# A change to a kernel

A Trainium2 kernel in Tile. Each change is traced through the code before it is run; then its result is given, and at the end why.

## The inputs

From the reference program:

~~~python
kernel_name = 'mk_decoder_postln_d1_seqx_r4_22a964'
~~~

The reference program's inputs, by name, type and shape:

~~~text
x: float32 [32, 256, 256]
ctx_1024: float32 [32, 120, 256]
L0_attn_latent_w: float32 [256, 72]
L0_attn_latent_b: float32 [72]
L0_attn_Wd_w: float32 [16, 256, 72]
L0_attn_Wd_b: float32 [16, 72]
L0_attn_out_w: float32 [1152, 256]
L0_attn_out_b: float32 [256]
L0_xattn_Wq: float32 [256, 16, 64]
L0_xattn_Wk: float32 [256, 16, 64]
L0_xattn_Wv: float32 [256, 16, 64]
L0_xattn_Wo: float32 [16, 64, 256]
L0_ffn_gate_w: float32 [16, 256]
L0_ffn_Wg: float32 [16, 512, 256]
L0_ffn_Wu: float32 [16, 512, 256]
L0_ffn_Wd: float32 [16, 256, 512]
L0_ffn_Ws_g: float32 [512, 256]
L0_ffn_Ws_u: float32 [512, 256]
L0_ffn_Ws_d: float32 [256, 512]
~~~

## The kernel

This version passes the check below. Parts that the changes do not touch are left out, as marked.

~~~python
from contextlib import ExitStack
import concourse.bass as bass
import concourse.tile as tile
from concourse import mybir
from concourse._compat import with_exitstack
from concourse.masks import make_identity
F32 = mybir.dt.float32
AF = mybir.ActivationFunctionType
ALU = mybir.AluOpType
AX = mybir.AxisListType
PSUM = bass.MemoryType.PSUM
P = 128
NEG = -1.0e30
EPS = 1e-5
@with_exitstack
def decoder_kernel(
    ctx: ExitStack,
    tc: tile.TileContext,
    x: bass.AP,
    ctxT: bass.AP,
    latent_w: bass.AP,
    latent_b: bass.AP,
# ... lines 23 to 38 left out
):
    nc = tc.nc
    B, T, C = x.shape
    S2 = ctxT.shape[2]
    L = latent_w.shape[1]
    H = wd_w.shape[1] // L
    DH = wq.shape[1] // H
    E, _, F = wg.shape
    CAP = int(T * 2.0 / E)
    TC = T // P
    DC = C // P
    FC = F // P
    HG = 4
    NG = H // HG
    ZC = H * L // P
    QC = H * DH // P
    HB = min(16, B)
    BG = P // E
    BQ = P // CAP
    NBK = HB // BQ
    SBK = BG // BQ
    XW = C + E
    LM = 64
    LR = L - LM
    KB = 32
    RB = P // KB
    QW = P // BQ
    QSCALE = 1.0 / float(C // H) ** 0.5
    XSCALE = float(DH) ** -0.5
    assert TC == 2 and DC == 2 and B % HB == 0 and HB % BG == 0
    assert LR * NG == 32 and HG == 4 and DH == 64 and ZC == H * LM // P + 1 and QC == 2 * HG
    assert CAP == 32 and BG * E == P and BG % BQ == 0 and HB * CAP <= 512 and NBK == 4
    const = ctx.enter_context(tc.tile_pool(name="const", bufs=1))
    dram = ctx.enter_context(tc.tile_pool(name="dram", bufs=1, space=bass.MemoryType.DRAM))
    keep = ctx.enter_context(tc.tile_pool(name="keep", bufs=1))
    ps = ctx.enter_context(tc.tile_pool(name="ps", bufs=2, space=PSUM))
    ident = const.tile([P, P], F32, name="ident")
    make_identity(nc, ident)
    mask = const.tile([P, 3 * P], F32, name="mask")
# ... lines 78 to 87 left out
    for r in range(RB):
        rows = slice(r * KB, (r + 1) * KB)
        own = mask[rows, 2 * P :]
        if r:
            nc.gpsimd.memset(own[:, 0 : r * KB], NEG)
        nc.gpsimd.tensor_copy(own[:, rows], mask[rows, rows])
    rows_i = const.tile([P, 1], mybir.dt.int32, name="rows_i")
    nc.gpsimd.iota(rows_i, pattern=[[0, 1]], base=0, channel_multiplier=1)
# ... lines 96 to 98 left out
    row0 = const.tile([P, 1], F32, name="row0")
    nc.vector.tensor_copy(row0, rows_i)
    nc.vector.tensor_scalar(row0, row0, float(T), None, ALU.mult)
    mhalf = const.tile([P, TC], F32, name="mhalf")
    nc.gpsimd.memset(mhalf, -0.5)
    warm = const.tile([P, 1], F32, name="warm")
    cold = ps.tile([P, 512], F32, tag="l", bufs=2, name="cold")
    def warm_up(n):
        for _ in range(n):
            nc.tensor.matmul(cold[:, 0:P], ident, ident, start=True, stop=True)
    BUFS = {"l": 2, "r": 6}
    def bank(tag, shape, name):
        n = 1
        for s in shape[1:]:
            n *= s
        t = ps.tile([P, 512], F32, tag=tag, bufs=BUFS[tag], name=name)[: shape[0], :n]
        if len(shape) == 3:
            t = t.rearrange("p (a b) -> p a b", a=shape[1])
        return t
    def urgent():
        return tc.high_priority(offset=600)
    def moments(pool, r, name):
        n = r.shape[1]
        mv = pool.tile([P, n, 2], F32, tag="mv", bufs=2, name=f"mv_{name}")
        rstd = pool.tile([P, n], F32, tag="rstd", bufs=2, name=f"rstd_{name}")
        with urgent():
            st = pool.tile([P, n, 6], F32, tag="st", bufs=2, name=f"st_{name}")
# ... lines 126 to 132 left out
    def normalised(dst, r, mv, rstd):
        with urgent():
            for t in range(r.shape[1]):
                nc.vector.tensor_scalar(
                    dst[:, t, :],
                    r[:, t, :],
                    mv[:, t, 0:1],
                    rstd[:, t : t + 1],
                    ALU.subtract,
                    ALU.mult,
                )
    def layernorm(pool, dst, r, name):
        normalised(dst, r, *moments(pool, r, name))
    def transposed(dst, src, name):
        turned = bank("r", [P, DC, T], name)
        for d in range(DC):
            for t in range(TC):
                nc.tensor.transpose(
                    turned[:, d, t * P : (t + 1) * P], src[t][:, d * P : (d + 1) * P], ident
                )
        with urgent():
            nc.vector.tensor_copy(dst, turned)
    def project(acc, pairs):
        n = len(pairs)
        for i, (lhsT, rhs) in enumerate(pairs):
            nc.tensor.matmul(acc, lhsT, rhs, start=(i == 0), stop=(i == n - 1))
    scs = [keep.tile([P, TC, BG, E], F32, name=f"sc_{g}") for g in range(B // BG)]
    offs = [keep.tile([P, SBK, E], mybir.dt.int32, name=f"offs_{g}") for g in range(B // BG)]
    xrows = [dram.tile([BQ * T, XW], F32, tag=f"rows{k}", name=f"rows_{k}") for k in range(B // BQ)]
    acc = [dram.tile([BQ * T, C], F32, tag=f"acc{k}", name=f"acc_{k}") for k in range(B // BQ)]
    x2ts = [dram.tile([P, DC, 2, T], F32, tag=f"x2t{k}", name=f"x2t_{k}") for k in range(B // 2)]
    def block_rows(s):
        return slice((s % BQ) * T, (s % BQ + 1) * T)
    cross_pools = ExitStack()
    cw = cross_pools.enter_context(tc.tile_pool(name="cw", bufs=1))
    ap = cross_pools.enter_context(tc.tile_pool(name="ca", bufs=2))
    score_pools = ExitStack()
    kp = score_pools.enter_context(tc.tile_pool(name="kw", bufs=1, side="right"))
    self_pools = ExitStack()
    wp = self_pools.enter_context(tc.tile_pool(name="sw", bufs=1))
    sp = self_pools.enter_context(tc.tile_pool(name="sa", bufs=2))
    LW = LM + HG * LR
    lat_sb = kp.tile([P, DC, LW], F32, name="lat_sb")
    latb = wp.tile([LW, 1], F32, name="latb")
    outb = wp.tile([P, C], F32, name="outb")
    wd_sb = kp.tile([P, DC, H * L], F32, name="wd_sb")
    wdb_sb = wp.tile([L, H], F32, name="wdb_sb")
    wdbs = wp.tile([P, ZC], F32, name="wdbs")
    ow_sb = wp.tile([P, ZC, C], F32, name="ow_sb")
    wq_sb = cw.tile([P, DC, H * DH], F32, name="wq_sb")
    wk_sb = kp.tile([P, DC, H * DH], F32, name="wk_sb")
    wv_sb = kp.tile([P, DC, H * DH], F32, name="wv_sb")
    wo_sb = cw.tile([P, QC, C], F32, name="wo_sb")
    gw_sb = cw.tile([P, DC, QW], F32, name="gw_sb")
    kr = kp.tile([P, NG, T], F32, name="kr")
    nc.gpsimd.memset(kr, 0.0)
    nc.gpsimd.memset(gw_sb, 0.0)
    xsms = [[cw.tile([P, HG, P], F32, name=f"xsm_{o}_{k}") for k in range(2)] for o in range(2)]
# ... lines 191 to 195 left out
    def first_weights():
# ... lines 197 to 199 left out
        by_part = wd_w.rearrange("(c p) n -> p c n", p=P)
        for part in (slice(0, HG * L), slice(HG * L, H * L)):
            nc.sync.dma_start(out=raw[:, :, part], in_=by_part[:, :, part])
        nc.scalar.dma_start(out=latb[0:L], in_=latent_b.unsqueeze(1))
        for j in range(1, HG):
            nc.scalar.dma_start(
                out=latb[LM + j * LR : LM + (j + 1) * LR], in_=latent_b[LM:].unsqueeze(1)
            )
        nc.scalar.dma_start(out=wdb_sb, in_=wd_b)
        nc.scalar.activation(warm, mhalf[:, 0:1], AF.Exp)
        by_column = wd_b[LM:, :].rearrange("l (g j o) -> j (l g) o", j=HG, o=1)
        for j in range(HG):
            nc.sync.dma_start(
                out=wdbs[j * 32 : (j + 1) * 32, ZC - 1 : ZC], in_=by_column[j]
            )
        nc.vector.tensor_copy(
            lat_sb[:, :, L:].rearrange("p c (j l) -> p c j l", l=LR),
            lat_sb[:, :, LM:L].unsqueeze(2).to_broadcast([P, DC, HG - 1, LR]),
        )
        load(1)
        nc.sync.dma_start(out=outb, in_=out_b.partition_broadcast(P))
    def pack(copy, g):
        at = slice(2 * g * P, 2 * (g + 1) * P)
        copy(
            wd_sb[:, :, at].rearrange("p c (h l) -> p c h l", l=LM),
            by_head[:, :, g * HG : (g + 1) * HG, 0:LM],
        )
    def order_first():
        for odd in range(2):
            nc.vector.tensor_scalar(
                wdbs[odd * LM : (odd + 1) * LM, 0 : H // 2],
                wdb_sb[0:LM, :].rearrange("l (c two) -> l c two", two=2)[:, :, odd],
                QSCALE,
                None,
                ALU.mult,
            )
        pack(nc.vector.tensor_copy, 0)
    def order_others():
        nc.vector.tensor_scalar(
            wdbs[:, ZC - 1 : ZC], wdbs[:, ZC - 1 : ZC], QSCALE, None, ALU.mult
        )
        for d in range(DC):
            nc.vector.tensor_copy(
                wd_sb[:, d, H * LM :].rearrange("p (j l g) -> p j l g", j=HG, l=LR),
                by_head[:, d, :, LM:].rearrange("p (g j) l -> p j l g", j=HG),
            )
        for g in range(1, NG):
            pack(nc.gpsimd.tensor_copy, g)
    def load_weights(pairs):
        for t, w in pairs:
            nc.sync.dma_start(out=t, in_=w.rearrange("(c p) n -> p c n", p=P))
    def out_weights(part):
        by_pair = out_w.rearrange("(c two l) d -> two l c d", two=2, l=L)
        nc.sync.dma_start(
            out=ow_sb[part * LM : (part + 1) * LM, 0 : ZC - 1, :], in_=by_pair[part, 0:LM]
        )
        for h in range(part * H // 2, (part + 1) * H // 2):
            lo = h * LR
            nc.sync.dma_start(
                out=ow_sb[lo : lo + LR, ZC - 1, :], in_=out_w[h * L + LM : (h + 1) * L, :]
            )
    states = [{} for _ in range(B)]
    pairs = [{} for _ in range(B // 2)]
    def load(s):
        st = states[s]
        st["nm"] = f"{s}"
        st["x"] = sp.tile([P, TC, C], F32, tag="x", bufs=3, name=f"x_{s}")
        nc.sync.dma_start(out=st["x"], in_=x[s].rearrange("(t p) d -> p t d", p=P))
        st["xb"] = sp.tile([P, C], F32, tag="xb", bufs=1, name=f"xb_{s}")
        for r in range(RB):
            t0 = T - (r + 1) * KB
            nc.sync.dma_start(out=st["xb"][r * KB : (r + 1) * KB, :], in_=x[s, t0 : t0 + KB, :])
    def load_context(m):
        pairs[m] = {"c": ap.tile([P, DC, 2, S2], F32, tag="c", bufs=2, name=f"c_{m}")}
        both_rows = ctxT[2 * m : 2 * m + 2].rearrange("s (c p) k -> p c s k", p=P)
        for c in range(DC):
            nc.sync.dma_start(out=pairs[m]["c"][:, c], in_=both_rows[:, c])
    def turn_x(s):
        st = states[s]
        st["xT"] = sp.tile([P, DC, T], F32, tag="xT", name=f"xT_{st['nm']}")
        transposed(st["xT"], (st["x"][:, 0, :], st["xb"]), f"pxT_{st['nm']}")
    def add_bias(s):
        st = states[s]
        for t in range(TC):
            nc.gpsimd.tensor_tensor(st["x"][:, t, :], st["x"][:, t, :], outb, ALU.add)
    def keys(s):
        st = states[s]
        pk = bank("r", [LW, T], f"pk_{st['nm']}")
        project(pk, [(lat_sb[:, c, :], st["xT"][:, c, :]) for c in range(DC)])
        st["kT"] = sp.tile([LW, T], F32, tag="kT", name=f"kT_{st['nm']}")
        st["kD"] = sp.tile([P, T], F32, tag="kD", name=f"kD_{st['nm']}")
        with urgent():
            nc.scalar.activation(st["kT"], pk, AF.Identity, bias=latb)
            nc.vector.tensor_scalar(st["kD"][LM:], pk[0:LM], latb[0:LM], None, ALU.add)
    def place_keys(s):
        for g in range(NG):
            nc.sync.dma_start(out=kr[g::NG, g, :], in_=states[s]["kT"][LM:, :])
    def values(s):
        st = states[s]
        pv = bank("r", [P, TC, L], f"pv_{st['nm']}")
        for t in range(TC):
            nc.tensor.transpose(
                pv[:, t, :], st["kT"][0:L, t * P : (t + 1) * P], ident[:L, :L]
            )
        v = sp.tile([P, TC, L], F32, tag="v", bufs=1, name=f"v_{st['nm']}")
        with urgent():
            nc.vector.tensor_copy(v, pv)
        st["v"] = dram.tile([P, TC, L], F32, tag="vd", bufs=2, name=f"vd_{st['nm']}")
        nc.sync.dma_start(out=st["v"], in_=v)
    def place_values(s):
        vals = states[s]["vals"] = sp.tile([P, RB, TC, L], F32, tag="vals", name=f"vals_{s}")
        by_block = states[s]["v"].rearrange("(b i) t l -> i b (t l)", i=KB)
        for r in range(RB):
            nc.sync.dma_start(
                out=vals[r * KB : (r + 1) * KB].rearrange("i b t l -> i b (t l)"),
                in_=by_block,
            )
    def query_rest(s):
        st = states[s]
        pq = bank("r", [P, T], f"pq8_{st['nm']}")
        w0 = (ZC - 1) * P
        project(pq, [(wd_sb[:, d, w0 : w0 + P], st["xT"][:, d, :]) for d in range(DC)])
        st["q8"] = sp.tile([P, T], F32, tag="q8", name=f"q8_{st['nm']}")
        with urgent():
            nc.scalar.activation(
                st["q8"], pq, AF.Identity, bias=wdbs[:, ZC - 1 : ZC], scale=QSCALE
            )
    def queries(s, g):
        st = states[s]
        q = sp.tile([P, 2, T], F32, tag="qT", bufs=2, name=f"qT_{st['nm']}_{g}")
        st["qT", g] = q
        c0 = 2 * g
        pq = bank("r", [P, 2, T], f"pq_{st['nm']}_{g}")
        for a in range(2):
            w0 = (c0 + a) * P
            project(
                pq[:, a, :],
                [(wd_sb[:, d, w0 : w0 + P], st["xT"][:, d, :]) for d in range(DC)],
            )
        with urgent():
            for a in range(2):
                nc.scalar.activation(
                    q[:, a, :],
                    pq[:, a, :],
                    AF.Identity,
                    bias=wdbs[:, c0 + a : c0 + a + 1],
                    scale=QSCALE,
                )
    SEG = (slice(0, P), slice(P, 3 * P))
    def scores(s, g):
        st = states[s]
        nm = f"{st['nm']}_{g}"
        pS = [bank("r", [P, 3 * P], f"pS_{nm}_{j}") for j in range(HG)]
        wide = range(TC - 1, -1, -1)
        for t in wide:
            for j in range(HG):
                rows = slice(j * 32, (j + 1) * 32)
                nc.tensor.matmul(
                    pS[j][:, SEG[t]],
                    st["q8"][rows, t * P : (t + 1) * P],
                    kr[rows, g, 0 : (t + 1) * P],
                    start=(t == TC - 1),
                    stop=False,
                )
        for a in range(2):
            for t in wide:
                for odd in range(2):
                    rows = slice(odd * LM, (odd + 1) * LM)
                    k = st["kD"] if odd else st["kT"]
                    nc.tensor.matmul(
                        pS[2 * a + odd][:, SEG[t]],
                        st["qT", g][rows, a, t * P : (t + 1) * P],
                        k[rows, 0 : (t + 1) * P],
                        start=False,
                        stop=(t == 0),
                    )
        sm = sp.tile([P, HG, 3 * P], F32, tag="sm", bufs=2, name=f"sm_{nm}")
        for j in range(HG):
            nc.vector.tensor_tensor(sm[:, j, :], pS[j], mask, ALU.add)
        st["sm", g] = sm
    def peaks(src, n, nm):
        nmax = ap.tile([P, n], F32, tag="nmax", bufs=8, name=f"nmax_{nm}")
        nc.vector.tensor_reduce(nmax, src, AX.X, ALU.max, negate=True)
        return nmax
    def exponentials(dst, src, nmax, nm):
        n = src.shape[1]
        rs = ap.tile([P, n, 1], F32, tag="rs", bufs=8, name=f"rs_{nm}")
        for a in range(n):
            nc.scalar.activation(
                dst[:, a, :],
                src[:, a, :],
                AF.Exp,
                bias=nmax[:, a : a + 1],
                accum_out=rs[:, a, :],
            )
        return rs
    def divide(dst, rs):
        nc.vector.reciprocal(rs, rs)
        nc.gpsimd.tensor_tensor(dst, dst, rs.to_broadcast(list(dst.shape)), ALU.mult)
    def peak(s, g):
        st = states[s]
        for t in range(TC):
            st["max", g, t] = peaks(st["sm", g][:, :, SEG[t]], HG, f"{st['nm']}_{g}_{t}")
    def ex(s, g, t):
        st = states[s]
        block = st["sm", g][:, :, SEG[t]]
        st["rs", g, t] = exponentials(block, block, st["max", g, t], f"{st['nm']}_{g}_{t}")
    def over(s, g, t):
        st = states[s]
        divide(st["sm", g][:, :, SEG[t]], st["rs", g, t])
    def weights(s, g):
        peak(s, g)
        for t in range(TC):
            ex(s, g, t)
            over(s, g, t)
    HH = H // 2
    def turn(s, g, t):
        st = states[s]
        k = g % 2
        if k == 0:
            st["d", t] = sp.tile(
                [P, (t + 1) * RB, HH, KB], F32, tag=f"d{t}", bufs=1, name=f"d_{s}_{g}_{t}"
            )
        nc.vector.transpose(
            st["d", t][:, :, k * HG : (k + 1) * HG, :].rearrange("p b h i -> p h b i"),
            st["sm", g][:, :, SEG[t]].rearrange("p h (b i) -> p h b i", i=KB),
        )
    def turns(s, g):
        for t in range(TC):
            turn(s, g, t)
    def keys_of(r):
        first = [(0, b, (b, 0)) for b in range(r + 1)]
        second = [(1, b, (b, 0)) for b in range(RB)]
        return first + second + [(1, RB + b, (b, 1)) for b in range(r, RB)]
    def weigh(s, half):
        st = states[s]
        pzs = [bank("r", [L, TC, HH * KB], f"pz_{st['nm']}_{half}_{r}") for r in range(RB)]
        steps = [keys_of(r) for r in range(RB)]
        for i in range(len(steps[0])):
            for r in range(RB):
                t, b, at = steps[r][i]
                rows = slice(r * KB, (r + 1) * KB)
                nc.tensor.matmul(
                    pzs[r][:, t, :],
                    st["vals"][rows, at[0], at[1], :],
                    st["d", t][rows, b].rearrange("p h i -> p (h i)"),
                    start=(i == 0),
                    stop=(i == len(steps[0]) - 1),
                )
        z = sp.tile([L, HH, T], F32, tag="z", bufs=1, name=f"z_{st['nm']}_{half}")
        blocks_of = z.rearrange("p h (b i) -> p b h i", i=KB)
        for r in range(RB):
            dst = blocks_of[:, r : 2 * RB - r : 2 * RB - 1 - 2 * r, :, :]
            src = pzs[r].rearrange("p t (h i) -> p t h i", i=KB)
            with urgent():
                if r % 2:
                    nc.vector.tensor_copy(dst, src)
                else:
                    nc.scalar.copy(dst, src)
        if half == 0:
            st["zT"] = sp.tile([P, ZC, T], F32, tag="zT", bufs=1, name=f"zT_{st['nm']}")
        rest = dram.tile([HH, LR, T], F32, tag=f"rest{half}", bufs=2, name=f"rest_{s}_{half}")
        nc.sync.dma_start(out=rest.rearrange("h l q -> l h q"), in_=z[LM:, :, :])
        for odd in range(2):
            nc.sync.dma_start(
                out=st["zT"][odd * LM : (odd + 1) * LM, half * HG : (half + 1) * HG, :],
                in_=z[0:LM, odd::2, :],
            )
        nc.sync.dma_start(
            out=st["zT"][half * LM : (half + 1) * LM, ZC - 1, :],
            in_=rest.rearrange("h l q -> (h l) q"),
        )
    def latent_out(s):
        st = states[s]
        po = bank("r", [P, TC, C], f"po_{st['nm']}")
        for t in range(TC):
            project(
                po[:, t, :],
                [(st["zT"][:, c, t * P : (t + 1) * P], ow_sb[:, c, :]) for c in range(ZC)],
            )
        r1 = ap.tile([P, TC, C], F32, tag="r", bufs=1, name=f"r1_{st['nm']}")
        with urgent():
            nc.vector.tensor_tensor(r1, po, st["x"], ALU.add)
        st["r1"] = r1
    def moments_x1(s):
        st = states[s]
        st["m1"] = moments(ap, st["r1"], f"1_{st['nm']}")
    def norm_x1(s):
        st = states[s]
        st["x1"] = ap.tile([P, TC, C], F32, tag="x1", name=f"x1_{st['nm']}")
        normalised(st["x1"], st["r1"], *st["m1"])
    def turn_x1(s):
        st = states[s]
        st["x1T"] = ap.tile([P, DC, T], F32, tag="xnT", bufs=1, name=f"x1T_{st['nm']}")
        transposed(st["x1T"], [st["x1"][:, t, :] for t in range(TC)], f"px1T_{st['nm']}")
    def cross_keys(m, n, chunks=(0, 2)):
        pair = pairs[m]
        if 0 in chunks:
            pair["kxT", 4 * n] = ap.tile(
                [P, 4, 2, S2], F32, tag=f"kxT{n}", bufs=1, name=f"kxT_{m}_{n}"
            )
        kxT = pair["kxT", 4 * n]
        for c in chunks:
            pkx = bank("r", [P, 2, 2 * S2], f"pkx_{m}_{n}_{c}")
            for a in range(2):
                w0 = (4 * n + c + a) * P
                project(
                    pkx[:, a, :],
                    [
                        (
                            wk_sb[:, d, w0 : w0 + P],
                            pair["c"][:, d].rearrange("p s k -> p (s k)"),
                        )
                        for d in range(DC)
                    ],
                )
            with urgent():
                nc.scalar.copy(kxT[:, c : c + 2].rearrange("p a s k -> p a (s k)"), pkx)
    def cross_values(s, n):
        st = states[s]
        c = pairs[s // 2]["c"][:, :, s % 2, :]
        if n == 0:
            st["vx"] = ap.tile([S2, H, DH], F32, tag="vx", bufs=2, name=f"vx_{st['nm']}")
# ... lines 523 to 532 left out
    def cross_queries(s, c0, c):
        st = states[s]
        if c == 0:
            st["qxT", c0] = ap.tile([P, HG, T], F32, tag="qxT", name=f"qxT_{st['nm']}_{c0}")
        pqx = bank("r", [P, 2, T], f"pqx_{st['nm']}_{c0 + c}")
        for a in range(2):
            w0 = (c0 + c + a) * P
            project(
                pqx[:, a, :],
                [(wq_sb[:, d, w0 : w0 + P], st["x1T"][:, d, :]) for d in range(DC)],
            )
        with urgent():
            nc.scalar.mul(st["qxT", c0][:, c : c + 2, :], pqx, XSCALE)
    def cross_scores(s, c0, t):
        st = states[s]
        nm = f"{st['nm']}_{c0}_{t}"
        pLs = [bank("l", [P, HG, S2], f"pL_{nm}_{odd}") for odd in range(2)]
        for j in range(HG):
            for odd in range(2):
                rows = slice(odd * DH, (odd + 1) * DH)
                nc.tensor.matmul(
                    pLs[odd][:, j, :],
                    st["qxT", c0][rows, j, t * P : (t + 1) * P],
                    pairs[s // 2]["kxT", c0][rows, j, s % 2, :],
                    start=True,
                    stop=True,
                )
        st["pL", c0, t] = pLs
    def cross_peak(s, c0, t):
        st = states[s]
        for odd in range(2):
            st["xmax", odd] = peaks(
                st["pL", c0, t][odd], HG, f"x{st['nm']}_{c0}_{t}_{odd}"
            )
    def cross_ex(s, c0, t, odd):
        st = states[s]
        nm = f"x{st['nm']}_{c0}_{t}_{odd}"
        sm = xsms[odd][t]
        st["xrs", odd] = exponentials(sm[:, :, 0:S2], st["pL", c0, t][odd], st["xmax", odd], nm)
        st["xsm", c0, t, odd] = sm
    def cross_over(s, c0, t, odd):
        st = states[s]
        divide(st["xsm", c0, t, odd][:, :, 0:S2], st["xrs", odd])
    def cross_weights(s, c0, t):
        cross_peak(s, c0, t)
        for odd in range(2):
            cross_ex(s, c0, t, odd)
            cross_over(s, c0, t, odd)
    def by_keys(s, c0, t):
        st = states[s]
        if ("xpt", c0) not in st:
            st["xpt", c0] = ap.tile(
                [P, TC * RB, 2 * HG, KB], F32, tag="xpt", bufs=1, name=f"xpt_{st['nm']}_{c0}"
            )
        return st["xpt", c0][:, t * RB : (t + 1) * RB, :, :]
    def cross_turn(s, c0, t, odd):
        st = states[s]
# ... lines 590 to 592 left out
        for j in range(HG):
            nc.tensor.transpose(pT[:, j, :], st["xsm", c0, t, odd][:, j, 0:S2], ident)
        src = pT.rearrange("p h (r i) -> p r h i", i=KB)
        with urgent():
            if odd:
                nc.scalar.copy(dst, src)
            else:
                nc.vector.tensor_copy(dst, src)
    def cross_spread(s, c0, t, odd):
        st = states[s]
        nm = f"{st['nm']}_{c0}_{t}"
        if odd == 0:
            st["xb"] = ap.tile([P, RB, 2 * HG, KB], F32, tag="xblk", bufs=1, name=f"xb_{nm}")
# ... lines 606 to 612 left out
        blocks_of = dram.tile([P, RB * n], F32, tag="xblk", bufs=4, name=f"xd_{nm}")
# ... lines 614 to 618 left out
    def cross_weigh(s, c0):
        st = states[s]
        if c0 == 0:
            st["cxT"] = ap.tile([P, QC, T], F32, tag="cxT", bufs=1, name=f"cxT_{st['nm']}")
        for j0 in range(0, HG, 2):
            pc = bank("r", [P, 2, T], f"pc_{st['nm']}_{c0}_{j0}")
            for a in range(2):
                for odd in range(2):
                    nc.tensor.matmul(
                        pc[odd * DH : (odd + 1) * DH, a, :],
                        st["vx"][:, 2 * (c0 + j0 + a) + odd, :],
                        st["xpt", c0][0:S2, :, odd * HG + j0 + a, :],
                        start=True,
                        stop=True,
                    )
            dst = st["cxT"][:, c0 + j0 : c0 + j0 + 2, :]
            with urgent():
                if j0:
                    nc.scalar.copy(dst, pc)
                else:
                    nc.vector.tensor_copy(dst, pc)
    def cross_out(s):
        st = states[s]
        po2 = bank("r", [P, TC, C], f"po2_{st['nm']}")
        for t in range(TC):
            project(
                po2[:, t, :],
                [(st["cxT"][:, c, t * P : (t + 1) * P], wo_sb[:, c, :]) for c in range(QC)],
            )
        r2 = ap.tile([P, TC, C], F32, tag="r", bufs=1, name=f"r2_{st['nm']}")
        with urgent():
            nc.vector.tensor_tensor(r2, po2, st["x1"], ALU.add)
        st["r2"] = r2
    def moments_x2(s):
        st = states[s]
        st["m2"] = moments(ap, st["r2"], f"2_{st['nm']}")
    def norm_x2(s):
        st = states[s]
        st["x2"] = ap.tile([P, TC, C], F32, tag="x2", bufs=1, name=f"x2_{st['nm']}")
        normalised(st["x2"], st["r2"], *st["m2"])
    def store_x2(s):
        st = states[s]
        rows = xrows[s // BQ][block_rows(s), 0:C]
        nc.sync.dma_start(out=rows.rearrange("(t p) d -> p t d", p=P), in_=st["x2"])
        sums = acc[s // BQ][block_rows(s), :]
        nc.sync.dma_start(out=sums.rearrange("(t p) d -> p t d", p=P), in_=st["x2"])
    def turn_x2(s):
        st = states[s]
        b, i = divmod(s, BQ)
        if i == 0:
            blocks[b] = ap.tile([P, DC, BQ, T], F32, tag="x2T", bufs=1, name=f"x2T_{b}")
        x2T = blocks[b][:, :, i, :]
        transposed(x2T, [st["x2"][:, t, :] for t in range(TC)], f"px2T_{st['nm']}")
        nc.sync.dma_start(out=x2ts[s // 2][:, :, s % 2, :], in_=x2T)
        states[s] = {}
    def route(b):
        pg = bank("r", [P, T], f"pg_{b}")
        for d in range(DC):
            for i in range(BQ):
                nc.tensor.matmul(
                    pg[i * QW : (i + 1) * QW, :],
                    gw_sb[:, d, :],
# ... lines 681 to 684 left out
        gT = ap.tile([P, T], F32, tag="gT", bufs=1, name=f"gT_{b}")
# ... lines 686 to 688 left out
    def score(b):
        pg = bank("r", [P, TC * BQ, QW], f"pgT_{b}")
        gT = blocks.pop(b)
        for t in range(TC):
            nc.tensor.transpose(
                pg[:, t * BQ : (t + 1) * BQ, :].rearrange("p i e -> p (i e)"),
                gT[:, t * P : (t + 1) * P],
                ident,
            )
        n = TC * BQ
        logits = pg[:, :, 0:E]
        gmax = ap.tile([P, n], F32, tag="gmax", bufs=1, name=f"gmax_{b}")
        ge = ap.tile([P, n, E], F32, tag="gexp", bufs=1, name=f"gexp_{b}")
        gsum = ap.tile([P, n, 1], F32, tag="gsum", bufs=1, name=f"gsum_{b}")
        nc.vector.tensor_reduce(gmax, logits, AX.X, ALU.max, negate=True)
        nc.vector.tensor_tensor(
            ge, logits, gmax.unsqueeze(2).to_broadcast([P, n, E]), ALU.add
        )
        nc.scalar.activation(ge, ge, AF.Exp)
        nc.vector.tensor_reduce(gsum.rearrange("p n o -> p (n o)"), ge, AX.X, ALU.add)
        nc.vector.reciprocal(gsum, gsum)
        g, i0 = b // SBK, b % SBK * BQ
        for t in range(TC):
            sc = scs[g][:, t, i0 : i0 + BQ, :]
            half = slice(t * BQ, (t + 1) * BQ)
            nc.vector.tensor_tensor(
                sc, ge[:, half, :], gsum[:, half, :].to_broadcast([P, BQ, E]), ALU.mult
            )
            rows = xrows[b][:, C:].rearrange("(i t p) e -> t p i e", t=TC, p=P)
            nc.sync.dma_start(out=rows[t], in_=sc)
    def select(g):
        sc = scs[g]
        pst = bank("r", [P, T], f"pst_{g}")
        for t in range(TC):
            nc.tensor.transpose(
                pst[:, t * P : (t + 1) * P], sc[:, t].rearrange("p b e -> p (b e)"), ident
            )
        left = ap.tile([P, T], F32, tag="left", bufs=1, name=f"left_{g}")
        with urgent():
            nc.vector.tensor_copy(left, pst)
        idx = ap.tile([P, CAP], mybir.dt.uint32, tag="idx", bufs=1, name=f"idx_{g}")
        ats[g] = left, idx
    def choose(g, k):
        left, idx = ats[g]
        best = ap.tile([P, 8], F32, tag="best", name=f"best_{g}_{k}")
        nc.vector.max(best, left)
        nc.vector.max_index(idx[:, k * 8 : (k + 1) * 8], best, left)
        if k < CAP // 8 - 1:
            nc.vector.match_replace(out=left, in_to_replace=best, in_values=left, imm_value=-1.0)
            return
        at = ap.tile([P, CAP], F32, tag="at", bufs=2, name=f"at_{g}")
        nc.vector.tensor_copy(at, idx)
        nc.vector.tensor_scalar(at, at, row0, None, ALU.add)
        ats[g] = at
    def place(g):
        pat = bank("r", [CAP, BG, E], f"pat_{g}")
        nc.tensor.transpose(pat.rearrange("c b e -> c (b e)"), ats.pop(g), ident)
        for q in range(BQ):
            for k in range(SBK):
                nc.vector.tensor_copy(
                    offs[g][q * CAP : (q + 1) * CAP, k, :], pat[:, k * BQ + q, :]
                )
    ats = {}
    blocks = {}
    def run(step, s, *args):
        if 0 <= s < B:
            step(s, *args)
    def routed(n):
        return 3 <= n < B and (n - 2) % BQ == 0
    def both(step, s, *args):
        for odd in range(2):
            run(step, s, *args, odd)
    def select_or_place(n):
        if n - 3 >= BG and (n - 3) % BG == 0:
            place((n - 3) // BG - 1)
        if n - 3 >= 0 and (n - 2) % BG == 0:
            select((n - 3) // BG)
    def first_round():
        scores(0, 0)
        queries(0, 1)
        turn_x(1)
        queries(0, 2)
        keys(1)
        weights(0, 0)
        scores(0, 1)
        query_rest(1)
        cross_keys(0, 0)
        turns(0, 0)
        weights(0, 1)
        out_weights(0)
        scores(0, 2)
        queries(0, 3)
        turns(0, 1)
        weights(0, 2)
        load_weights([(wv_sb, wv)])
        out_weights(1)
        queries(1, 0)
        cross_keys(0, 1)
        weigh(0, 0)
        scores(0, 3)
        turns(0, 2)
        place_keys(1)
        add_bias(0)
        add_bias(1)
        values(1)
        weights(0, 3)
        place_values(1)
        load_weights([(wq_sb, wq), (wo_sb, wo), (gw_sb[:, :, 0:E], gate_w)])
        turns(0, 3)
    def first_half(n):
        odd = n % 2 and n > 1
        run(load, n + 1)
        scores(n, 0)
        run(cross_scores, n - 2, 4, 0)
        run(moments_x2, n - 3)
        run(cross_values, n - 1, 0)
        peak(n, 0)
        if n == 1:
            queries(1, 1)
        run(norm_x2, n - 3)
        run(store_x2, n - 3)
        ex(n, 0, 0)
        run(cross_peak, n - 2, 4, 0)
        if n != 1:
            queries(n, 1)
        over(n, 0, 0)
        if odd:
            run(cross_values, n - 1, 1)
        ex(n, 0, 1)
        if odd:
            cross_keys(n // 2, 0, (0,))
        over(n, 0, 1)
        run(turn_x2, n - 3)
        run(cross_ex, n - 2, 4, 0, 0)
        run(cross_over, n - 2, 4, 0, 0)
        weigh(n - 1, 1)
        if routed(n):
            route((n - 3) // BQ)
        turn(n, 0, 0)
        run(cross_weigh, n - 2, 0)
        run(cross_ex, n - 2, 4, 0, 1)
        run(cross_over, n - 2, 4, 0, 1)
        best_of(n, 0)
        scores(n, 1)
        run(cross_scores, n - 2, 4, 1)
        peak(n, 1)
        ex(n, 1, 0)
        ex(n, 1, 1)
        run(cross_peak, n - 2, 4, 1)
        over(n, 1, 0)
        turn(n, 0, 1)
        over(n, 1, 1)
        run(cross_ex, n - 2, 4, 1, 0)
        run(cross_ex, n - 2, 4, 1, 1)
        turn(n, 1, 0)
        both(cross_spread, n - 2, 4, 0)
        run(cross_over, n - 2, 4, 1, 0)
        latent_out(n - 1)
        moments_x1(n - 1)
        run(cross_over, n - 2, 4, 1, 1)
        run(turn_x, n + 1)
        queries(n, 2)
        if odd:
            cross_keys(n // 2, 0, (2,))
        else:
            run(cross_values, n - 1, 1)
        norm_x1(n - 1)
        turn_x1(n - 1)
        run(keys, n + 1)
        if routed(n):
            score((n - 3) // BQ)
        if n % 2 == 0 and 2 <= n < B - 2:
            load_context(n // 2 + 1)
        turn(n, 1, 1)
        cross_queries(n - 1, 0, 0)
        both(cross_spread, n - 2, 4, 1)
        cross_queries(n - 1, 0, 2)
        best_of(n, 1)
    def second_half(n):
        odd = n % 2 and n > 1
        scores(n, 2)
        cross_scores(n - 1, 0, 0)
        cross_queries(n - 1, 4, 0)
        peak(n, 2)
        ex(n, 2, 0)
        cross_peak(n - 1, 0, 0)
        over(n, 2, 0)
        cross_queries(n - 1, 4, 2)
        ex(n, 2, 1)
        if odd:
            cross_keys(n // 2, 1, (0,))
        queries(n, 3)
        over(n, 2, 1)
        run(add_bias, n + 1)
        cross_ex(n - 1, 0, 0, 0)
        cross_over(n - 1, 0, 0, 0)
        cross_ex(n - 1, 0, 0, 1)
        best_of(n, 2)
        weigh(n, 0)
        cross_over(n - 1, 0, 0, 1)
        turn(n, 2, 0)
        run(cross_weigh, n - 2, 4)
        turn(n, 2, 1)
        scores(n, 3)
        cross_scores(n - 1, 0, 1)
        run(queries, n + 1, 0)
        peak(n, 3)
        ex(n, 3, 0)
        run(place_keys, n + 1)
        both(cross_spread, n - 1, 0, 0)
        cross_peak(n - 1, 0, 1)
        run(query_rest, n + 1)
        over(n, 3, 0)
        ex(n, 3, 1)
        if odd:
            cross_keys(n // 2, 1, (2,))
        run(values, n + 1)
        run(place_values, n + 1)
        over(n, 3, 1)
        cross_ex(n - 1, 0, 1, 0)
        turn(n, 3, 0)
        cross_over(n - 1, 0, 1, 0)
        cross_ex(n - 1, 0, 1, 1)
        best_of(n, 3)
        turn(n, 3, 1)
        cross_over(n - 1, 0, 1, 1)
        both(cross_spread, n - 1, 0, 1)
        run(cross_out, n - 2)
        select_or_place(n)
    def best_of(n, k):
        if n - 3 >= BG and (n - 3) % BG == 0:
            choose((n - 3) // BG - 1, k)
    last = B - 1
    def last_scores():
        scores(last, 2)
        cross_scores(last - 1, 0, 0)
        cross_queries(last - 1, 4, 0)
        weights(last, 2)
        cross_queries(last - 1, 4, 2)
        cross_keys(last // 2, 1)
        queries(last, 3)
        cross_weights(last - 1, 0, 0)
        cross_values(last, 0)
        weigh(last, 0)
        cross_weigh(last - 2, 4)
        scores(last, 3)
        cross_scores(last - 1, 0, 1)
        turns(last, 2)
        weights(last, 3)
        both(cross_turn, last - 1, 0, 0)
        cross_weights(last - 1, 0, 1)
        cross_values(last, 1)
    def last_weights():
        fill(1)
        turns(last, 3)
        finish_cross(last - 2)
        cross_scores(last - 1, 4, 0)
        both(cross_turn, last - 1, 0, 1)
        cross_weights(last - 1, 4, 0)
        fill(1)
        weigh(last, 1)
        cross_weigh(last - 1, 0)
        turn_x2(last - 2)
        latent_out(last)
        moments_x1(last)
        norm_x1(last)
    def finish_cross(s):
        cross_out(s)
        moments_x2(s)
        norm_x2(s)
        store_x2(s)
    every = {getattr(mybir.EngineType, n) for n in ("PE", "SP", "DVE", "Activation", "Pool")}
    with tc.manual_schedule(engines=every):
        warm_up(5)
        load(0)
        first_weights()
        turn_x(0)
        order_first()
        warm_up(3)
        keys(0)
        queries(0, 0)
        place_keys(0)
        order_others()
        query_rest(0)
        load_weights([(wk_sb, wk)])
        load_context(0)
        values(0)
        place_values(0)
        load_context(1)
    by_hand = {mybir.EngineType.PE, mybir.EngineType.Activation}
    with tc.manual_schedule(engines={*by_hand, mybir.EngineType.SP}):
        first_round()
    with tc.manual_schedule(engines={*by_hand, mybir.EngineType.DVE, mybir.EngineType.Pool}):
        for n in range(1, last):
            first_half(n)
            second_half(n)
        first_half(last)
    with tc.manual_schedule(engines=by_hand):
        last_scores()
    score_pools.close()
    expert_pools = ExitStack()
    ep = expert_pools.enter_context(tc.tile_pool(name="fe", bufs=2, side="right"))
    cols = HB * CAP
    assert cols == 2 * T
    class Expert:
        def __init__(self, part, e):
            self.e = e
            self.nm = f"{part}_{e}"
            self.blocks = range(part * NBK, (part + 1) * NBK)
        def rows(self, b):
            at = offs[b // SBK][:, b % SBK, self.e : self.e + 1]
            return bass.IndirectOffsetOnAxis(ap=at, axis=0)
        def load(self):
            e = self.e
            self.wg = ep.tile([P, DC, F], F32, tag="wg", name=f"wg_{self.nm}")
            nc.sync.dma_start(out=self.wg, in_=wg[e].rearrange("(c p) f -> p c f", p=P))
            self.wu = ep.tile([P, DC, F], F32, tag="wu", name=f"wu_{self.nm}")
            nc.sync.dma_start(out=self.wu, in_=wu[e].rearrange("(c p) f -> p c f", p=P))
        def gather(self):
            self.xe = ep.tile([P, NBK, XW], F32, tag="xe", bufs=3, name=f"xe_{self.nm}")
            for k, b in enumerate(self.blocks):
                nc.gpsimd.indirect_dma_start(
                    out=self.xe[:, k, :], out_offset=None, in_=xrows[b], in_offset=self.rows(b)
                )
        def load_down(self):
            self.wd = fp.tile([P, FC, C], F32, tag="wd", name=f"wd_{self.nm}")
            nc.sync.dma_start(out=self.wd, in_=wd[self.e].rearrange("(c p) d -> p c d", p=P))
        def turn(self):
            self.xT = fp.tile([P, DC, cols], F32, tag="xeT", bufs=3, name=f"xeT_{self.nm}")
            for d in range(DC):
                px = bank("r", [P, cols], f"px_{self.nm}_{d}")
                for k in range(NBK):
                    nc.tensor.transpose(
                        px[:, k * P : (k + 1) * P], self.xe[:, k, d * P : (d + 1) * P], ident
                    )
                with urgent():
                    if d % 2:
                        nc.scalar.copy(self.xT[:, d, :], px)
                    else:
                        nc.vector.tensor_copy(self.xT[:, d, :], px)
        def begin(self):
            pass
        def down(self, k0):
            k0 *= 2
            eo = fp.tile([P, 2, C], F32, tag="eo", bufs=4, name=f"eo_{self.nm}_{k0}")
            pd = bank("r", [P, 2, C], f"pd_{self.nm}_{k0}")
            for k in range(2):
                tok = slice((k0 + k) * P, (k0 + k + 1) * P)
                project(pd[:, k, :], [(self.hT[:, j, tok], self.wd[:, j, :]) for j in range(FC)])
            for k in range(2):
                score = self.xe[:, k0 + k, C + self.e : C + self.e + 1]
                if k % 2:
                    nc.scalar.activation(eo[:, k, :], pd[:, k, :], AF.Copy, scale=score)
                else:
                    nc.vector.tensor_scalar(eo[:, k, :], pd[:, k, :], score, None, ALU.mult)
            for k in range(2):
                b = self.blocks[k0 + k]
                nc.gpsimd.indirect_dma_start(
                    out=acc[b],
                    out_offset=self.rows(b),
                    in_=eo[:, k, :],
                    in_offset=None,
                    compute_op=ALU.add,
                )
    class Shared:
        def __init__(self, pair):
            self.pair = pair
            self.nm = f"s{pair}"
        def load(self):
            if self.pair == 0:
                nc.sync.dma_start(out=wsg_sb, in_=ws_g.rearrange("(c p) f -> p c f", p=P))
                nc.sync.dma_start(out=wsu_sb, in_=ws_u.rearrange("(c p) f -> p c f", p=P))
            self.wg, self.wu, self.wd = wsg_sb, wsu_sb, wsd_sb
        def gather(self):
            self.xT = fp.tile([P, DC, cols], F32, tag="xeT", bufs=3, name=f"fx2T_{self.nm}")
            nc.sync.dma_start(out=self.xT, in_=x2ts[self.pair].rearrange("p c i t -> p c (i t)"))
        def load_down(self):
            if self.pair == 0:
                nc.sync.dma_start(out=wsd_sb, in_=ws_d.rearrange("(c p) d -> p c d", p=P))
        def turn(self):
            pass
        def begin(self):
            self.backs = []
            for s in (2 * self.pair, 2 * self.pair + 1):
                back = fp.tile([P, TC, C], F32, tag="back", bufs=4, name=f"back_{s}")
                rows = acc[s // BQ][block_rows(s), :]
                nc.sync.dma_start(out=back, in_=rows.rearrange("(t p) d -> p t d", p=P))
                self.backs.append(back)
        def down(self, i):
            s = 2 * self.pair + i
            back = self.backs[i]
            rows = out[s].rearrange("(t p) d -> p t d", p=P)
            parts = [slice(0, TC)] if s < B - 1 else [slice(t, t + 1) for t in range(TC)]
            for part in parts:
                tokens = range(part.start, part.stop)
                po = bank("r", [P, len(tokens), C], f"pfo_{s}_{part.start}")
                for k, t in enumerate(tokens):
                    tok = slice(i * T + t * P, i * T + (t + 1) * P)
                    project(
                        po[:, k, :], [(self.hT[:, j, tok], self.wd[:, j, :]) for j in range(FC)]
                    )
                half = back[:, part, :]
                nc.vector.tensor_tensor(half, po, half, ALU.add)
                layernorm(fp, half, half, f"3_{s}_{part.start}")
                nc.sync.dma_start(out=rows[:, part, :], in_=half)
    def gated(unit):
        unit.hT = fp.tile([P, FC, cols], F32, tag="hT", bufs=1, name=f"hT_{unit.nm}")
        for j in range(FC):
            f = slice(j * P, (j + 1) * P)
            pg = bank("r", [P, cols], f"pg_{unit.nm}_{j}")
            project(pg, [(unit.wg[:, d, f], unit.xT[:, d, :]) for d in range(DC)])
# ... lines 1100 to 1102 left out
            gl = fp.tile([P, cols], F32, tag="gl", name=f"gl_{unit.nm}_{j}")
# ... lines 1104 to 1106 left out
    def feed_forward():
        units = []
        for part in range(B // HB):
            units += [Expert(part, e) for e in range(E)]
            units += [Shared(pair) for pair in range(part * HB // 2, (part + 1) * HB // 2)]
        for unit in units[0:2]:
            unit.load()
# ... lines 1114 to 1120 left out
        yield
        for u, unit in enumerate(units):
            unit.begin()
            yield from gated(unit)
# ... lines 1125 to 1135 left out
    def fill(stretches):
        for _ in range(stretches):
            next(work)
# ... lines 1139 to 1143 left out
    fw = expert_pools.enter_context(tc.tile_pool(name="fw", bufs=1))
    fp = expert_pools.enter_context(tc.tile_pool(name="fp", bufs=2))
    wsg_sb = fw.tile([P, DC, F], F32, name="wsg_sb")
    wsu_sb = fw.tile([P, DC, F], F32, name="wsu_sb")
    wsd_sb = fw.tile([P, FC, C], F32, name="wsd_sb")
    with tc.manual_schedule(engines=pinned):
# ... lines 1150 to 1155 left out
        fill(1)
        cross_queries(last, 0, 0)
        cross_queries(last, 0, 2)
        cross_queries(last, 4, 0)
        cross_queries(last, 4, 2)
        cross_scores(last, 0, 0)
        cross_weights(last, 0, 0)
# ... lines 1163 to 1203 left out
def kernel(**inputs):
# ... lines 1205 to 1210 left out
    C = a["x"].shape[2]
# ... lines 1212 to 1231 left out
    }
    nc = _bacc.Bacc("TRN2", target_bir_lowering=False, num_devices=1)
    arrays, args = {}, []
    for name, v in laid_out.items():
        v = _np.ascontiguousarray(v)
        arrays[f"in_{name}_dram"] = v
        args.append(
            nc.dram_tensor(
# ... lines 1240 to 1242 left out
    args.append(
        nc.dram_tensor("out_0_dram", a["x"].shape, _mybir.dt.float32, kind="ExternalOutput").ap()
# ... lines 1245 to 1250 left out
~~~

## The check

Each version is built for the chip and then run in the instruction-level simulator with its race detector on. The run must end, and the outputs must be finite and agree with the reference within bounds. A version can fail by a data race, a semaphore race, a deadlock, NaN or inf, wrong values, a read of memory that it has not written, or a refusal by the build. The simulator fills memory that was never written with NaN and refuses most reads of bytes that still belong to an earlier tile. Tile gives a tile its slot at its first write; tiles of one tag take their slots in the order in which the code first writes them, while other ready work may be reordered; a deadlock over slots is found when the kernel is built. The race detector takes semaphore waits and drains, with what follows from them, as order. Queue order serves between TensorE's matmuls and transposes, except in the row-tile case below; on another engine it does not order a compute instruction's write after an earlier compute instruction's read, whatever the distance. It also counts as data races, when nothing orders them, two engines on one PSUM bank and 32-partition quadrant, reads included; two matmuls from different row tiles of one tiling mode into one bank and quadrant; and two Pool instructions in which different Q7 cores both read or both write the same 16 partitions, the cores being counted from each operand's start partition. A wait on an engine's compute instruction covers its earlier compute instructions. Most reads of SBUF or PSUM bytes last written under another tensor's name are refused, padding included.

## Change 1, to the kernel above

~~~diff
--- before.py
+++ after.py
@@ -346,33 +346,37 @@
                     scale=QSCALE,
                 )
     SEG = (slice(0, P), slice(P, 3 * P))
-    def scores(s, g):
+    def scores(s, g, halves_first=False):
         st = states[s]
         nm = f"{st['nm']}_{g}"
         pS = [bank("r", [P, 3 * P], f"pS_{nm}_{j}") for j in range(HG)]
         wide = range(TC - 1, -1, -1)
-        for t in wide:
-            for j in range(HG):
-                rows = slice(j * 32, (j + 1) * 32)
-                nc.tensor.matmul(
-                    pS[j][:, SEG[t]],
-                    st["q8"][rows, t * P : (t + 1) * P],
-                    kr[rows, g, 0 : (t + 1) * P],
-                    start=(t == TC - 1),
-                    stop=False,
-                )
-        for a in range(2):
+        def quarters(first):
             for t in wide:
-                for odd in range(2):
-                    rows = slice(odd * LM, (odd + 1) * LM)
-                    k = st["kD"] if odd else st["kT"]
+                for j in range(HG):
+                    rows = slice(j * 32, (j + 1) * 32)
                     nc.tensor.matmul(
-                        pS[2 * a + odd][:, SEG[t]],
-                        st["qT", g][rows, a, t * P : (t + 1) * P],
-                        k[rows, 0 : (t + 1) * P],
-                        start=False,
-                        stop=(t == 0),
+                        pS[j][:, SEG[t]],
+                        st["q8"][rows, t * P : (t + 1) * P],
+                        kr[rows, g, 0 : (t + 1) * P],
+                        start=(first and t == TC - 1),
+                        stop=(not first and t == 0),
                     )
+        def halves(first):
+            for a in range(2):
+                for t in wide:
+                    for odd in range(2):
+                        rows = slice(odd * LM, (odd + 1) * LM)
+                        k = st["kD"] if odd else st["kT"]
+                        nc.tensor.matmul(
+                            pS[2 * a + odd][:, SEG[t]],
+                            st["qT", g][rows, a, t * P : (t + 1) * P],
+                            k[rows, 0 : (t + 1) * P],
+                            start=(first and t == TC - 1),
+                            stop=(not first and t == 0),
+                        )
+        for i, part in enumerate((halves, quarters) if halves_first else (quarters, halves)):
+            part(i == 0)
         sm = sp.tile([P, HG, 3 * P], F32, tag="sm", bufs=2, name=f"sm_{nm}")
         for j in range(HG):
             nc.vector.tensor_tensor(sm[:, j, :], pS[j], mask, ALU.add)
@@ -764,7 +768,7 @@
         if n - 3 >= 0 and (n - 2) % BG == 0:
             select((n - 3) // BG)
     def first_round():
-        scores(0, 0)
+        scores(0, 0, halves_first=True)
         queries(0, 1)
         turn_x(1)
         queries(0, 2)
@@ -779,26 +783,26 @@
         scores(0, 2)
         queries(0, 3)
         turns(0, 1)
-        weights(0, 2)
         load_weights([(wv_sb, wv)])
         out_weights(1)
         queries(1, 0)
         cross_keys(0, 1)
-        weigh(0, 0)
+        weights(0, 2)
         scores(0, 3)
-        turns(0, 2)
         place_keys(1)
         add_bias(0)
         add_bias(1)
         values(1)
         weights(0, 3)
+        weigh(0, 0)
+        turns(0, 2)
         place_values(1)
         load_weights([(wq_sb, wq), (wo_sb, wo), (gw_sb[:, :, 0:E], gate_w)])
         turns(0, 3)
     def first_half(n):
         odd = n % 2 and n > 1
         run(load, n + 1)
-        scores(n, 0)
+        scores(n, 0, halves_first=(n == 1))
         run(cross_scores, n - 2, 4, 0)
         run(moments_x2, n - 3)
         run(cross_values, n - 1, 0)
@@ -843,11 +847,14 @@
         turn(n, 1, 0)
         both(cross_spread, n - 2, 4, 0)
         run(cross_over, n - 2, 4, 1, 0)
+        if n == 1:
+            queries(n, 2)
         latent_out(n - 1)
         moments_x1(n - 1)
         run(cross_over, n - 2, 4, 1, 1)
         run(turn_x, n + 1)
-        queries(n, 2)
+        if n != 1:
+            queries(n, 2)
         if odd:
             cross_keys(n // 2, 0, (2,))
         else:
@@ -873,7 +880,8 @@
         ex(n, 2, 0)
         cross_peak(n - 1, 0, 0)
         over(n, 2, 0)
-        cross_queries(n - 1, 4, 2)
+        if n != 1:
+            cross_queries(n - 1, 4, 2)
         ex(n, 2, 1)
         if odd:
             cross_keys(n // 2, 1, (0,))
@@ -914,6 +922,8 @@
         cross_over(n - 1, 0, 1, 1)
         both(cross_spread, n - 1, 0, 1)
         run(cross_out, n - 2)
+        if n == 1:
+            cross_queries(n - 1, 4, 2)
         select_or_place(n)
     def best_of(n, k):
         if n - 3 >= BG and (n - 3) % BG == 0:
~~~

### Trace

1. Inventory of the hunks, in order.
 - `scores` gains `halves_first`, and its two matmul groups become `quarters(first)` and `halves(first)`. Touched: four tag "r" banks, start/stop flags, `q8`, `kr`, `kT`, `kD`, `qT`.
 - `first_round` calls `scores(0, 0, halves_first=True)`.
 - `first_round`: `weights(0, 2)` moves behind `cross_keys(0, 1)`; `weigh(0, 0)` and `turns(0, 2)` move behind `weights(0, 3)`. Touched: tags sm, d0/d1, z, zT, r, SP order.
 - `first_half(1)` calls `scores(1, 0, halves_first=True)`.
 - `first_half(1)`: `queries(1, 2)` moves before `latent_out(0)`. Tags qT, r.
 - `second_half(1)`: `cross_queries(0, 4, 2)` moves to the end. Tags qxT, xnT, r.

2. Default path of `scores`. With quarters first, `start=(first and t == TC - 1)` is True at t=1 and `stop=(not first and t == 0)` is False. Halves then have start False and stop at t=0. These flags equal the old ones, and `part(i == 0)` fixes the order.

3. Halves first, flags by hand, TC=2, `wide` = 1, 0. At a=0, t=1: odd 0 writes pS[0][:, 128:384] and odd 1 writes pS[1][:, 128:384], both with start. At a=0, t=0: columns 0:128 of the same banks, start False. a=1 does this for pS[2] and pS[3]. Does the t=0 write add to stale data? The PSUM page of the Trainium skill says a `first_mm` clears the bits of the whole 2 KiB bank over the quadrants written, here all four as M is 128. Columns 0:128 therefore find clear bits and overwrite. Each bank gets exactly one start.

4. Quarters second: t=1, j=0..3 add to 128:384 of pS[j]; t=0 adds to 0:128 with stop. All those bits were set by halves in the same bank. The sum is q8·kr plus qT·k for the same (j = 2a+odd) pairs. Only fp32 rounding order differs. All 384 columns are written before `nc.vector.tensor_tensor(sm[:, j, :], pS[j], mask, ALU.add)`.

5. Row tiles: can two matmuls of one tiling mode from different row tiles meet in one bank? In halves, bank 2a+odd is fed only by rows 64*odd. In quarters, bank j is fed only by rows 32*j. Inside each mode each bank has one row tile. Between the modes bank 2 sees rows 0:64 and then 64:96, a different mode, and the collision clause names one tiling mode. The pairing of tiles with banks is unchanged; only which comes first is swapped. A bank's previous tile was evacuated before the first write, since the slot is given by a release.

6. Operands of `scores(0, 0)`: are the halves' inputs ready earlier than the quarters'? `keys(0)` writes kT and kD[64:], and `queries(0, 0)` writes both a of qT. `place_keys(0)` and `query_rest(0)` also precede in code. For `scores(1, 0)`, `queries(1, 0)`, `keys(1)`, `query_rest(1)` and `place_keys(1)` stand in `first_round`. Every read is of written data.

7. `first_round`, the sm tag, 2 slots. sm_0_0 takes A and sm_0_1 takes B; sm_0_2 takes A after `turns(0, 0)`; sm_0_3 takes B after `turns(0, 1)`. Does `scores(0, 3)` now wait on something behind it? `turns(0, 1)` stands before it and needs `weights(0, 1)` only. Then sm_1_0 needs A, released by `turns(0, 2)`, earlier than `first_half(1)`. No cycle.

8. The d tags, bufs=1. `turn(0, 2, t)` has k=0 and makes a new tile, replacing `st["d", t]`. Would `weigh(0, 0)` read the new one? It still stands ahead of `turns(0, 2)`, so it reads g=0 and g=1 from the old tile. The new tile's first write waits for the PE matmuls of `weigh(0, 0)`, which wait on nothing from `turns(0, 2)`. Ahead of them on PE are `scores(0, 3)` and `values(1)`, whose banks DVE frees; the sm_0_3 slot comes from `turns(0, 1)`.

9. Tag "r", 6 banks: queries(1,0) 1, cross_keys(0,1) 2, scores(0,3) 4, values(1) 1, weigh 4. Each tile's last reader stands inside the same function. ACT order is the copies of cross_keys, the exponentials of (0,2), those of (0,3), then the even copies of `weigh`. The (0,3) exponentials need pS_0_3, ahead of weigh on PE. So no ACT wait points at a later PE instruction that waits on ACT.

10. DVE and Pool are not pinned in `first_round`. Could an urgent DVE copy for `z` block the sm adds? The copy waits for pz matmuls, which follow `scores(0, 3)` and may wait for a bank from the sm_0_3 adds. A scheduler putting that copy first would need to issue it before its producer was ready; the tag order keeps pz behind pS, so this stays a small residual only.

11. SP is pinned: place_keys(1), v_1 to DRAM, the z DMAs, place_values(1), then weights. `place_keys(1)` overwrites `kr` and still follows `scores(0, 3)` in code, so the write-after-read is tracked. The z DMAs wait for z, which needs only vals_0, d and banks. vals has 2 slots, so vals_1 needs none from `weigh(0, 0)`. `wv_sb`, used later, is loaded before all of these. SP makes no circle.

12. qT, 2 slots: 0_0, 0_1, 0_2, 0_3, 1_0, 1_1, 1_2. qT_1_0 replaces 0_2, last read by `scores(0, 2)`, ahead. qT_1_1 replaces 0_3, read by `scores(0, 3)`, ahead of `first_half(1)`. The moved qT_1_2 replaces 1_0, read by `scores(1, 0)`, ahead. `wd_sb` and xT_1 are intact: `turn_x(2)` takes the slot of xT_0, whose last user `queries(0, 3)` is long past. `scores(1, 2)` comes later and finds the tile filled, once only, as the other call is under `if n != 1`.

13. `cross_queries(0, 4, 2)` at the end of `second_half(1)`. It reads x1T_0, tag xnT bufs=1. The next x1T is x1T_1, in `first_half(2)`, behind. It writes columns 2:4 of qxT_0_4, allocated by the c=0 call. Does anyone read these earlier? `cross_scores(0, 0, *)` reads `("qxT", 0)`. The first reader of `("qxT", 4)` is `run(cross_scores, n - 2, 4, 0)` at n=2, behind the new place. qxT_1_0 comes later still and replaces qxT_0_0, whose last reader is `cross_scores(0, 0, 1)`. With PE and ACT pinned in code order, the pair (matmul, `nc.scalar.mul`) needs only an "r" bank released by earlier code. At n=1 `cross_out` is skipped and `select_or_place` does nothing (n-3 negative). `cross_spread` is partly left out; its printed lines touch neither qxT nor x1T.

14. For n from 2 on both conditions give the old position, and `last_scores` is not changed. `first_half(last)` has last > 1, so its order is the old one. No tile, shape or pool size grows, and no operand changes engine.

15. Weighing: flags, bank bits, slots and dictionary replacement all hold. The riskiest new access is the quarters adding in banks opened by the halves; it is closed by `start=(first and t == TC - 1)` with one row tile per bank in each mode. The residual is the unpinned DVE order in `first_round`. The forecast is that this version will pass.

Verdict before the run: it passes the check (chance of passing: 88 in 100).

### Result

The version passed the check. It also gave the right result on a Trainium2 chip.

## Why change 1 passed

A near version read memory that it had not written, or went out of bounds:

~~~text
RuntimeError: Attempt to read data for sbuf tensor d_0_2_0_503 (id: 77) accessed memory that's potentially conflicting with
  - d_0_0_0_388 (line 424, id: 63)
~~~

From that version to this one:

~~~diff
--- before.py
+++ after.py
@@ -784,10 +784,9 @@
         queries(0, 3)
         turns(0, 1)
-        weights(0, 2)
         load_weights([(wv_sb, wv)])
         out_weights(1)
         queries(1, 0)
         cross_keys(0, 1)
-        turns(0, 2)
+        weights(0, 2)
         scores(0, 3)
         place_keys(1)
@@ -797,4 +796,5 @@
         weights(0, 3)
         weigh(0, 0)
+        turns(0, 2)
         place_values(1)
         load_weights([(wq_sb, wq), (wo_sb, wo), (gw_sb[:, :, 0:E], gate_w)])
~~~

The most fragile point is the name `st["d", t]`. In `turn`, `k = g % 2`, and `if k == 0` makes a new tile, so `turns(0, 2)` rebinds the name while `weigh(0, 0)` needs the tile filled by `turns(0, 0)` and `turns(0, 1)`. The change moves both calls but keeps `weigh(0, 0)` ahead of `turns(0, 2)`, as the kernel before it did.

The near version put `turns(0, 2)` before `scores(0, 3)`, and so before `weigh(0, 0)`. The asserts give H = 16 and HH = 8. `turn(0, 2, t)` writes only heads 0:4 of the new tile, through `k * HG : (k + 1) * HG`. `weigh` reads all eight with `st["d", t][rows, b].rearrange("p h i -> p (h i)")`. With bufs=1 the new tile has the old slot, so heads 4:8 were still bytes of the old tile: the message names a read of `d_0_2_0_503` conflicting with `d_0_0_0_388`. The rule is the check's: most reads of SBUF or PSUM bytes last written under another tensor's name are refused. Tracking cannot save this, since Python had already bound the wrong tile. Heads 0:4 would have been those of g=2 as well. The near version on a chip: not run.

In `scores`, `start=(first and t == TC - 1)` opens each bank once in either order; the PSUM page says that clears the whole bank's bits over the quadrants written.

The trace in hindsight. The forecast was right. Step 8 decided it: it asked whether `weigh(0, 0)` would read the new tile, and closed this with the call order, exactly what the near version breaks. It did not spell out that heads 4:8 would be unwritten. Steps 3 to 5 closed the flag swap, and steps 12 and 13 the two moved calls. Step 10 rested on a guess about how unpinned DVE work is scheduled; the pass settles that no deadlock over slots arose in this build. Step 13 touched `cross_spread`, partly left out, and relied on its printed lines only. The correct chip result supports step 5 on swapping the two tiling modes within a bank.

To carry over. When calls that share a dictionary entry are reordered, find which call rebinds it to a new tile, and check that every reader of the old tile is traced before that call; dependency tracking follows the tile bound at trace time.
